# A change to a kernel

A Trainium2 kernel in raw Bass. Each change is traced through the code before it is run; then its result is given, and at the end why.

## The inputs

From the reference program:

~~~python
kernel_name = 'mk_flamingo_gated_d1_seqx_r4_c88f54'
~~~

The reference program's inputs, by name, type and shape:

~~~text
x: float32 [32, 112, 256]
ctx_1024: float32 [32, 375, 256]
g_xattn: float32 [1]
g_ffn: float32 [1]
L0_xattn_Wq: float32 [256, 256]
L0_xattn_bq: float32 [256]
L0_xattn_Wk: float32 [256, 256]
L0_xattn_bk: float32 [256]
L0_xattn_Wv: float32 [256, 256]
L0_xattn_bv: float32 [256]
L0_xattn_Wo: float32 [256, 256]
L0_xattn_bo: float32 [256]
L0_xattn_w1: float32 [64, 3]
L0_xattn_b1: float32 [64]
L0_xattn_w2: float32 [64, 64]
L0_xattn_b2: float32 [64]
L0_xattn_w3: float32 [1, 64]
L0_xattn_b3: float32 [1]
L0_ffn_w_gate: float32 [1024, 256]
L0_ffn_w_up: float32 [1024, 256]
L0_ffn_w_down: float32 [256, 1024]
~~~

## The kernel

This version passes the check below. Parts that the changes do not touch are left out, as marked.

~~~python
import math
from contextlib import ExitStack
import concourse.bass as bass
from concourse import mybir
F32 = mybir.dt.float32
BF16 = mybir.dt.bfloat16
ALU = mybir.AluOpType
ACT = mybir.ActivationFunctionType
AX = mybir.AxisListType
B, SQ, SK, D = 32, 112, 375, 256
H, DK = 16, 16
P = 128
C = D // P
# ... lines 14 to 19 left out
F = 1024
FC = F // P
# ... lines 22 to 37 left out
K_AHEAD = 2
Q_AHEAD = 2
V_LAG = 2
BACK = 26
O_LAG = 4
P_LAG = 5
LN_GROUPS = [(0, 1), (1, 4), (4, 10)]
HOMED = 4
LN2 = math.log(2.0)
TILES = B * SQ // P
GROUP = 2
# ... lines 49 to 58 stand in the diff
def gated_block(nc, x_d, ctx_d, cst, out_d):
    qbounce = nc.dram_tensor("qbounce", (KRING, PARTS, DK * H, SQ), BF16).ap()
    x2_d = nc.dram_tensor("x2_dram", (B, SQ, D), F32).ap()
    x2_rows = x2_d.rearrange("b s d -> (b s) d")
    out_rows = out_d.rearrange("b s d -> (b s) d")
    es = ExitStack()
    with es:
        def sb(name, shape, dt=F32):
            return es.enter_context(nc.sbuf_tensor(name, shape, dt))
        def ps(name, shape, dt=F32):
            return es.enter_context(nc.psum_tensor(name, shape, dt))
        def sem(name):
            return es.enter_context(nc.semaphore(name))
        wq, wk, wv, wo = (sb(f"w{n}_sb", [P, C, D]) for n in "qkvo")
        bq, bk = sb("bq_sb", [P, C]), sb("bk_sb", [P, C])
        bv, bo = sb("bv_sb", [P, D]), sb("bo_sb", [P, D])
# ... lines 75 to 78 left out
        ident, identb = sb("ident_sb", [P, P]), sb("identb_sb", [P, P], BF16)
# ... lines 80 to 83 left out
        xn, xnt = sb("xn", [SQ, D]), sb("xnt", [P, C, SQ])
# ... lines 85 to 104 left out
        rl, on, onn, ong = sb("rl", [SQ, H]), sb("on", [SQ, D]), sb("onn", [SQ, D]), sb("ong", [SQ, D])
        ot = sb("ot", [P, C, SQ])
        xa, xm, x2 = sb("xa", [SQ, 2, D]), sb("xm", [SQ, 2, D]), sb("x2", [SQ, 2, D])
        xt = sb("xt", [P, 2, D])
# ... lines 109 to 112 left out
        def x_row(b):
            return x_in_pt[:, b * D:(b + 1) * D]
        FW = D * F // P
# ... lines 116 to 121 left out
        st2, mv2 = sb("st2", [P, TILES, 6]), sb("mv2", [P, TILES, 2])
        rstd2, vpe2, less_half = sb("rstd2", [P, TILES]), vpe, sb("less_half", [P, 1])
        xmax, xsc, xinv = sb("xmax", [P, TILES]), sb("xsc", [P, TILES]), sb("xinv", [P, TILES])
        xneg = xinv
        gsc, usc = sb("gsc", [P, TILES]), sb("usc", [P, TILES])
        hmax, hrec, hinv, ysc = sb("hmax", [P, TILES]), sb("hrec", [P, TILES]), sb("hinv", [P, TILES]), sb("ysc", [P, TILES])
        xl = ctxt[:, 2:4].rearrange("p i c k -> p (i c k)")[:, 0:2 * GROUP * D].rearrange("p (i g d) -> p i g d", i=2, g=GROUP)
        fxn = ex[:, :, :].rearrange("p a k -> p (a k)")[:, 0:2 * GROUP * D].rearrange("p (i g d) -> p i g d", i=2, g=GROUP)
        fxq = qp[:, :, :, :, :].rearrange("p i r c q -> p (i r c q)")[:, 0:2 * GROUP * D].rearrange("p (i g d) -> p i g d", i=2, g=GROUP)
# ... lines 131 to 133 left out
        room_at = [0]
        def roomy(ring, elements, bf16=False):
            first = room_at[0]
            each = elements // 2 if bf16 else elements
            room_at[0] = first + ring * each
            view = room.ap().bitcast(BF16) if bf16 else room.ap()
            scale = 2 if bf16 else 1
            return [view[:, scale * (first + i * each):scale * (first + (i + 1) * each)] for i in range(ring)]
        sg, hhf = roomy(2, F), roomy(HHRING, F + FLOOR)
        hh = [v[:, 0:F] for v in hhf]
# ... lines 144 to 150 stand in the diff
            return [slice(0, F // 2), slice(F // 2, F)] if n == TILES - 1 else [slice(0, F)]
        def step_of(n):
            return n // GROUP if n < TILES - GROUP else n - (TILES - GROUP) // GROUP
        def in_step(j):
# ... lines 155 to 160 stand in the diff
        def need(k):
            return (P * k + P - 1) // SQ
        def xqt(k):
            slot = k % (GROUP * TAILED)
            home, at = (in_kp, slot) if slot < 17 else (in_kf, slot - 17) if slot < EARLY_TILES else (in_ctx, slot - EARLY_TILES)
            return home[:, at * D:(at + 1) * D].rearrange("p (c r) -> p c r", c=C)
        p_s = [ps(f"p_s{i}", [P, 2, 512]) for i in range(2)]
        p_t = [ps(f"p_t{i}", [P, 512]) for i in range(2)]
        p_o = ps("p_o", [P, 512])
        p_m = ps("p_m", [P, 512])
        RIDE, RIDE_H, RIDE_G = SK, H // 4 * SQ, H // 4 * SQ + 2 * H
        ride = [p_s[i][:, :, RIDE:RIDE + SQ] for i in range(2)]
# ... lines 173 to 181 left out
        tail_ride = p_s[0][:, 1, 0:C * SQ].rearrange("p (c q) -> p c q", c=C)
        p_g, p_u = p_s[0], p_s[1]
        p_y = [p_o, p_m]
        def st_home(r, i):
            return p_s[1][:, i, :] if r + BACK >= TAIL and r % 2 == 1 else p_t[i][:, :]
        def ride_of(t, m5):
            return last_ride if m5 == B - 1 else tail_ride if t >= TAIL else ride[t % 2]
        def p_xq(i):
            home = p_s[0].ap().bitcast(BF16).rearrange("p b k -> p (b k)") if i < EARLY_GROUPS else p_t[1].ap().bitcast(BF16)
            return home[:, 0:GROUP * D].rearrange("p (g c r) -> p g c r", g=GROUP, c=C)
# ... lines 192 to 209 left out
        s_qd = sem("s_q_in_dram")
        s_s, s_max, s_e1, s_bn = sem("s_scores"), sem("s_max"), sem("s_exp1"), sem("s_bn")
        s_mp, s_mpx, s_mt, s_mtc, s_mrow = sem("s_m_split"), sem("s_m_chain"), sem("s_m_transposed"), sem("s_m_copied"), sem("s_m_rows")
        s_feat, s_fx, s_fr = sem("s_feats"), sem("s_feat_chain"), sem("s_feat_recip")
        s_h1, s_g1, s_h2, s_g2, s_h3, s_lt, s_ltx, s_c = (sem(f"s_mlp_{i}") for i in ("h1", "g1", "h2", "g2", "h3", "logt", "clip", "c"))
        s_st, s_e2, s_pv, s_oc = sem("s_scores_t"), sem("s_exp2"), sem("s_pv"), sem("s_o_copied")
        s_ob, s_rl, s_on, s_onx, s_ong = (sem(f"s_o_{i}") for i in ("back", "recip", "normed", "guard_chain", "guarded"))
        s_ott, s_otc, s_op, s_xb, s_x2 = sem("s_ot"), sem("s_ot_copied"), sem("s_o_projected"), sem("s_xb"), sem("s_x2")
        s_wl = [sem(f"s_f_weights{i}") for i in range(3)]
        s_gfl, s_abs, s_tot, s_tn, s_scl, s_fw = (sem(f"s_f_{i}") for i in (
# ... lines 220 to 238 stand in the diff
        WRAW_AT, ABS_AT, TOT_AT, VA_AT = (6, 1, 3), ((13, 14), (9, 10), (11, 12)), 15, (20, 25, 26)
# ... lines 240 to 245 stand in the diff
        FIRST_STACK, X2_AT = -10, -8
        REST_VAR, REST_SQRT, REST_RSTD = 6 * SLOTS + 6, 6 * SLOTS + 7, 7 * SLOTS + 1
        def ln_group(x):
            return next(i for i, (first, end) in enumerate(LN_GROUPS) if first <= x < end)
        def pair_at(t, lag):
            j, off = divmod(t - PAIR_AT - lag, 3)
            return j if off == 0 and 0 <= j < PAIRS else None
        def count(per_batch, n, extra=0):
            return per_batch * n + extra
        def ring_count(per_use, n, ring):
            return per_use * (n // ring + 1)
# ... lines 257 to 282 left out
        def pair_of(n):
            return n % 2 == 0 and 2 <= n <= B
        def roomy_row(n):
            return pair_of(n) and n < B
        def queries_at(n):
            return 0 if roomy_row(n - 1) else 1
        def turned(t):
            n, p = divmod(t, SLOTS)
            x = n + 1 + Q_AHEAD if p == 7 and pair_of(n) else n + Q_AHEAD if p == 0 and not pair_of(n - 1) else B
            return x if 0 <= x < B else None
# ... lines 293 to 299 stand in the diff
            return SLOTS * n + 5 if n > B - 2 else SLOTS * (n + n % 2) + 7
        def stat_load_slot(b):
            return SLOTS * (b + P_LAG + 1) + 6 if b + P_LAG + 2 > B - 2 else SLOTS * (b + P_LAG + 2)
        def group_at(t, lag):
            i, odd = divmod(t - X_AT - lag, 2)
            return i if odd == 0 and 0 <= i < TAILED else None
        def timeline(slot, tile):
            for t in range(-SLOTS * K_AHEAD, SLOTS * (B + P_LAG + 1) + 7):
                slot(t)
                if t in BETWEEN:
                    tile(BETWEEN[t])
            for s in range(len(BETWEEN), TILES + Y_LAG + 3):
# ... lines 312 to 314 left out
        def _(sp):
# ... lines 316 to 321 left out
            def load_x(i):
                first, end = LN_GROUPS[i]
                sp.dma_start(x_in_pt[:, first * D:end * D].rearrange("s (b d) -> s b d", d=D), x_d[first:end].rearrange("b s d -> s b d")).then_inc(s_xs[i], 16)
# ... lines 325 to 342 left out
                    dst = kst[0][i * DK:(i + 1) * DK].rearrange("d (h c) k -> d h c k", c=C)[:, :, 0, 0:SK]
                    sp.dma_start(dst, kp[:, 0, 0, part, :]).then_inc(s_kst[0], 16)
            def stack_k(f, c):
                sp.wait_ge(s_kp2, count(2, f, c + 1))
                for i, part in enumerate(K_STACK):
                    dst = kst[f % KRING][i * DK:(i + 1) * DK].rearrange("d (h c) k -> d h c k", c=C)[:, :, c, 0:SK]
                    sp.dma_start(dst, kp[:, f % 2, c, part, :]).then_inc(s_kst[f % KRING], 16)
            def bounce_q(f):
                sp.wait_ge(s_qp2, count(1, f, 1))
                sp.dma_start(qbounce[f % KRING].rearrange("r (p c) q -> p r (c q)", c=C),
# ... lines 353 to 359 stand in the diff
            def slot(t):
                n, p = divmod(t, SLOTS)
                f = n + 2
                if p == 1 and 0 <= n and n + 3 < B:
                    if n + 3 >= CRING:
                        sp.wait_ge(s_vmm, count(3, n + 3 - CRING, 3))
                    load_ctx(n + 3)
                if p == 3 and 0 <= n - 1 < B:
                    b = n - 1
                    sp.wait_ge(s_mtc, count(1, b, 1))
# ... lines 370 to 407 left out
                for k in range(TILES):
                    if t == stat_load_slot(need(k)):
                        sp.wait_ge(s_x2d[need(k) % 2], ring_count(16, need(k), 2))
                        if k >= 2:
                            sp.wait_ge(s_bn2, count(1, k - 2, 1))
                        else:
                            sp.wait_ge(s_pbn, PAIRS)
                        sp.dma_start(xt[:, k % 2, :], x2_rows[P * k:P * (k + 1)]).then_inc(s_xl2[k % 2], 16)
                i = group_at(t, -3)
                if i is not None:
                    if i == 0:
                        sp.wait_ge(s_vmm, count(3, 27, 3))
# ... lines 420 to 448 stand in the diff
            pool.wait_ge(s_prp, PRP_ONES)
            nc.gpsimd.memset(stacks[0:MROW + PARTS, :, :, SK:SKP].rearrange("p i h k -> p (i h) k"), 0.0).then_inc(s_prp, 1)
            pool.wait_ge(s_prp, PRP_ONES + 1)
            nc.gpsimd.memset(room[MROW:MROW + PARTS, 0:H * SKP // 2], TWO_ONES).then_inc(s_prp, 1)
# ... lines 453 to 459 stand in the diff
                    pool.wait_ge(s_kp2, 2)
                if b >= 2:
                    pool.wait_ge(s_kst[(b - 2) % KRING], ring_count(192, b - 2, KRING))
                hi, mid, lo = (kp[:, b % 2, c, i] for i in range(PARTS))
                done = count(6, b, 3 * c) if b == 0 else count(6, b, 3 * c - 3)
                nc.gpsimd.tensor_scalar(hi, kf[:, c], 1.0, 0.0, ALU.mult, ALU.add).then_inc(s_kx, 1)
                pool.wait_ge(s_kx, done + 1)
                nc.gpsimd.tensor_tensor(kf[:, c], kf[:, c], hi, ALU.subtract).then_inc(s_kx, 1)
                pool.wait_ge(s_kx, done + 2)
                nc.gpsimd.tensor_scalar(mid, kf[:, c], 1.0, 0.0, ALU.mult, ALU.add).then_inc(s_kx, 1)
                pool.wait_ge(s_kx, done + 3)
                nc.gpsimd.tensor_tensor(lo, kf[:, c], mid, ALU.subtract).then_inc(s_kp2, 1)
            def split_q(b):
# ... lines 473 to 477 left out
                nc.gpsimd.tensor_scalar(hi, qf[:, :, :], 1.0, 0.0, ALU.mult, ALU.add).then_inc(s_qx, 1)
# ... lines 479 to 482 left out
                nc.gpsimd.tensor_scalar(mid, qf[:, :, :], 1.0, 0.0, ALU.mult, ALU.add).then_inc(s_qx, 1)
# ... lines 484 to 486 left out
            def slot(t):
                n, p = divmod(t, SLOTS)
                m, m5 = n - O_LAG, n - P_LAG
                if p == 0 and 0 <= n - 1 < B:
# ... lines 491 to 495 left out
                    nc.gpsimd.tensor_scalar(nmp[:, 0], src, 1.0, 0.0, ALU.mult, ALU.add).then_inc(s_mpx, 1)
# ... lines 497 to 499 left out
                    nc.gpsimd.tensor_scalar(nmp[:, 1], nmr[:, :], 1.0, 0.0, ALU.mult, ALU.add).then_inc(s_mpx, 1)
# ... lines 501 to 510 left out
                if p == 1 and 0 <= m5 < B:
# ... lines 512 to 515 left out
                    pool.wait_ge(s_xm[m5 % 2], ring_count(16, m5, 2))
                    nc.gpsimd.tensor_tensor(xm[:, m5 % 2, :], xm[:, m5 % 2, :], bo[0:SQ, :], ALU.add).then_inc(s_xb, 1)
                if p == 3 and 0 < n + Q_AHEAD < B:
                    split_q(n + Q_AHEAD)
                if p == 2 and pair_of(n):
# ... lines 521 to 530 left out
                    nc.gpsimd.tensor_scalar(fe[:, :], me, even / odd, 0.0, ALU.mult, ALU.add).then_inc(s_fx, 1)
                    nc.gpsimd.tensor_tensor(fb[:, :], me, mo, ALU.subtract).then_inc(s_fx, 1)
                    upto(1)
                    nc.gpsimd.tensor_tensor(fa[:, :], fe[:, :], mo, ALU.add).then_inc(s_fx, 1)
                    upto(3)
                    nc.gpsimd.tensor_scalar(fe[:, :], fb[:, :], even * odd / SK, 0.0, ALU.mult, ALU.add).then_inc(s_fx, 1)
                    nc.gpsimd.tensor_tensor(fc[:, :], ve, vo, ALU.add).then_inc(s_fx, 1)
                    nc.gpsimd.tensor_tensor(prod[:, :, :], sumq[:, t0:t0 + 2, :], sumk[:, t0:t0 + 2, :], ALU.mult).then_inc(s_fx, 1)
                    upto(4)
                    nc.gpsimd.tensor_tensor(fe[:, :], fe[:, :], fb[:, :], ALU.mult).then_inc(s_fx, 1)
                    upto(6)
                    nc.gpsimd.tensor_tensor(prodm[:, :, :, :], prod[:, :, :].unsqueeze(2).to_broadcast([P, 2, HG, C]),
                                            hmask[:, :].unsqueeze(1).unsqueeze(3).to_broadcast([P, 2, HG, C]), ALU.mult).then_inc(s_fx, 1)
                    upto(7)
                    nc.gpsimd.tensor_tensor(fc[:, :], fc[:, :], fe[:, :], ALU.add).then_inc(s_fx, 1)
                if p == 4 and pair_of(n):
                    j = n // 2
                    pool.wait_ge(s_fr, j)
                    nc.gpsimd.tensor_tensor(fd[:, :], fa[:, :], fa[:, :], ALU.mult).then_inc(s_feat, 1)
                    pool.wait_ge(s_feat, 2 * j - 1)
                    pool.wait_ge(s_fx, 9 * j)
                    nc.gpsimd.tensor_tensor(fd[:, :], fd[:, :], fc[:, :], ALU.mult).then_inc(s_feat, 1)
                if (p == 5 and n >= 0 or t == X2_AT) and 1 < n + 3 < B:
# ... lines 554 to 556 left out
                    if x >= HOMED:
                        pool.wait_ge(s_xa[x % 2], ring_count(16, x - HOMED, 2))
                    nc.gpsimd.tensor_scalar(xn[:, :], xa[:, x % 2, :] if x >= HOMED else x_row(x), mv[:, x, 0:1], rstd[:, x:x + 1], ALU.subtract, ALU.mult).then_inc(s_xn, 1)
                if p == 4 and 0 <= n + K_AHEAD < B:
                    split_k(n + K_AHEAD, 0)
                if p == 7 and 0 <= m < B:
# ... lines 563 to 568 left out
                    nc.gpsimd.tensor_tensor(ong[:, :], onn[:, :], on[:, :], ALU.add).then_inc(s_ong, 1)
                if t == 13:
                    pool.wait_ge(s_w, 16 * WEIGHTS)
                    pool.wait_ge(s_pra, 1)
                    nc.gpsimd.tensor_scalar(bo[:, :], bo[:, :], tg[:, 0:1], 0.0, ALU.mult, ALU.add).then_inc(s_smallw, 1)
                    for j, s in enumerate((1.0 / (SQ * SK), -1.0 / SQ, 1.0 / (SQ * (SK - 1.0) * (SK // 2) ** 2))):
                        nc.gpsimd.tensor_scalar(w1b[:, j], w1b[:, j], s, 0.0, ALU.mult, ALU.add).then_inc(s_smallw, 1)
                for h in range(2):
                    if t == SCALE_AT[0][h]:
                        pool.wait_ge(s_tn, TN_SCALE)
                        nc.gpsimd.tensor_scalar(wraw[0][:, in_half(h)], wraw[0][:, in_half(h)], wscale[:, 0:1], ROUND, ALU.mult, ALU.add).then_inc(s_sc0, 1)
                if t == UNCLIPPED_AT[2][1]:
                    pool.wait_ge(s_scl, 4)
                    nc.gpsimd.tensor_scalar(wq8[2][:, in_half(1)], wraw[2][:, in_half(1)], 1.0, -ROUND, ALU.mult, ALU.add).then_inc(s_raw2, 1)
# ... lines 583 to 592 left out
                    pool.wait_ge(s_raw, 5)
                    pool.wait_ge(s_raw2, 1)
                    nc.gpsimd.tensor_scalar(wq8[i][:, in_half(h)], wq8[i][:, in_half(h)], 1.0, -1.0, ALU.min, ALU.max).then_inc(s_fw, 1)
                i = group_at(t, 2)
                if i is not None:
                    quant_group(i)
                i = group_at(t, -1)
                if i is not None:
                    centre_group(i)
                if t == POW_AT:
                    inverse_roots(0, EARLY_TILES, 0)
# ... lines 604 to 622 stand in the diff
                pool.wait_ge(s_gr, count(1, i, 1))
                if i == 0:
                    pool.wait_ge(s_qd, 16 * B)
                if i >= 2:
                    pool.wait_ge(s_gt, count(1, i - 2, 1))
                nc.gpsimd.tensor_scalar(fxq[:, i % 2], fxn[:, i % 2], 1.0, -ROUND, ALU.mult, ALU.add).then_inc(s_gq, 1)
# ... lines 629 to 635 stand in the diff
                    if n == in_step(j)[0]:
                        first, end = n, n + len(in_step(j))
                        pool.wait_ge(s_hmx, end)
                        if j == 0:
                            pool.wait_ge(s_tn, TN_TGD)
                        nc.gpsimd.tensor_scalar(ysc[:, first:end], hmax[:, first:end], tgd[:, 0:1], 1.0 / 127.0, ALU.mult, ALU.mult).then_inc(s_ysc, 1)
                    k = n + 1
                    if on_pool(k):
                        pool.wait_ge(s_hinv, count(1, step_of(k), 1))
                        if k >= HRING:
                            pool.wait_ge(s_hq, count(1, k - HRING, 1))
                        nc.gpsimd.tensor_scalar(hr[k % HRING], hh[k % HHRING], hinv[:, k:k + 1], ROUND, ALU.mult, ALU.add).then_inc(s_hrp, 1)
                    pool.wait_ge(*rounded(n))
                    if n >= HRING:
                        pool.wait_ge(s_ht[n % HRING], ring_count(16, n - HRING, HRING))
                    half = halves(n)[0]
                    nc.gpsimd.tensor_scalar(hq[n % HRING][:, half], hr[n % HRING][:, half], 1.0, -ROUND, ALU.mult, ALU.add).then_inc(s_hq, 1)
# ... lines 653 to 662 stand in the diff
                    inverse_roots(EARLY_TILES, TILES, 1)
                if s in LATE_AT:
                    centre_group(LATE_AT[s])
            timeline(slot, tile)
        @block.vector
        def _(dve):
            steps = [0]
            def chain(ins, done, at):
                steps[0] += 1
                ins.then_inc(done, 1)
                dve.wait_ge(done, at)
            def ln_stats(i):
# ... lines 675 to 682 left out
                chain(nc.vector.tensor_scalar(vpe[0:SQ, first:end], mv[:, first:end, 1], EPS, None, ALU.add), s_ln, count(4, i, 3))
# ... lines 684 to 689 left out
            nc.vector.tensor_scalar(xn[:, :], x_row(0), mv[:, 0, 0:1], rstd[:, 0:1], ALU.subtract, ALU.mult).then_inc(s_xn, 1)
            dve.wait_ge(s_wq, 32)
            chain(nc.vector.tensor_scalar(wq[:, :, :], wq[:, :, :], 0.25, None, ALU.mult), s_pre, 1)
            chain(nc.vector.tensor_scalar(bq[:, :], bq[:, :], 0.25, None, ALU.mult), s_pre, WQ)
# ... lines 694 to 708 left out
            def setup(t):
# ... lines 710 to 714 left out
                if t == -14:
# ... lines 716 to 719 left out
                    nc.vector.tensor_scalar(xn[:, :], x_row(1), mv[:, 1, 0:1], rstd[:, 1:2], ALU.subtract, ALU.mult).then_inc(s_xn, 1)
                if t == -6:
                    dve.wait_ge(s_k, 16)
                    chain(nc.vector.tensor_copy(identb[:, :], ident[:, :]), s_pre, IDB)
                j = pair_at(t, PAIR_BN - PAIR_AT)
                if j is not None:
                    b = LN_REST + 2 * j
                    dve.wait_ge(s_xp[j % len(passing)], ring_count(16, j, len(passing)))
# ... lines 728 to 737 left out
                if t == REST_VAR:
                    dve.wait_ge(s_pag, PAIRS)
                    nc.vector.tensor_scalar(vpe[0:SQ, LN_REST:B], mv[:, LN_REST:B, 1], EPS, None, ALU.add).then_inc(s_ln, 1)
# ... lines 741 to 743 left out
            def slot(t):
                n, p = divmod(t, SLOTS)
                m, m5 = n - O_LAG, n - P_LAG
                def copy_v(b, ch):
# ... lines 748 to 752 left out
                    nc.vector.tensor_tensor(va[b % VRING][0:KEYS[ch], ch, :, 0:DK], p_m[0:KEYS[ch], 0:D].rearrange("k (h d) -> k h d", d=DK),
                                            bv[0:KEYS[ch], :].rearrange("k (h d) -> k h d", d=DK), ALU.add).then_inc(s_vc, 1)
# ... lines 755 to 761 left out
                if p == queries_at(n) + 1 and 0 <= n + Q_AHEAD < B:
# ... lines 763 to 766 left out
                    nc.vector.tensor_tensor(qf[:, :, :], p_m[:, 0:C * SQ].rearrange("p (c q) -> p c q", c=C),
                                            bq[:, :].unsqueeze(2).to_broadcast([P, C, SQ]), ALU.add).then_inc(s_qc, 1)
                    dve.wait_ge(s_qc, count(1, b, 1))
                    nc.vector.tensor_reduce(sumq[:, b % SRING, :], qf[:, :, :], axis=AX.X, op=ALU.add).then_inc(s_qs, 1)
                if p == 4 and 0 <= m5 < B:
                    dve.wait_ge(s_op, count(1, m5, 1))
                    dve.wait_ge(s_xb, count(1, m5, 1))
                    if m5 >= 2:
                        dve.wait_ge(s_x2d[m5 % 2], ring_count(16, m5 - 2, 2))
                    nc.vector.scalar_tensor_tensor(out=x2[:, m5 % 2, :], in0=p_m[0:SQ, 0:D], scalar=tg[0:SQ, 0:1], in1=xm[:, m5 % 2, :],
                                                   op0=ALU.mult, op1=ALU.add).then_inc(s_x2, 1)
                if p == 6 and 0 <= m < B:
# ... lines 779 to 784 left out
                    nc.vector.tensor_tensor(on[:, :].rearrange("q (h d) -> q h d", d=DK), ob[:, :, 0:DK],
                                            rl[:, :].unsqueeze(2).to_broadcast([SQ, H, DK]), ALU.mult).then_inc(s_on, 1)
# ... lines 787 to 809 left out
                if 0 <= t < SLOTS * B:
                    nc.vector.tensor_reduce(nm[:, n % RING, 2 * p:2 * p + 2], p_s[t % 2][0:SQ, :, 0:SK], axis=AX.X, op=ALU.max,
                                            negate=True).then_inc(s_max, 1)
                now = [k for k in range(TILES) if t == stat_slot(need(k))]
                for k in now:
                    dve.wait_ge(s_xl2[k % 2], ring_count(16, k, 2))
# ... lines 816 to 818 left out
                for k in now:
                    dve.wait_ge(s_bn2, k + 1)
                    nc.vector.bn_aggr(mv2[:, k], st2[:, k]).then_inc(s_ag, 1)
                setup(t)
                if t == TOT_AT:
                    dve.wait_ge(s_tot, 1)
                    nc.vector.tensor_scalar(wtot[:, :], p_t[0][:, 0:3], 1.0 / (D * F), None, ALU.mult).then_inc(s_tn, 1)
# ... lines 826 to 830 left out
                    nc.vector.tensor_tensor(tgd[:, :], tgf[:, :], wtot[:, 2:3], ALU.mult).then_inc(s_tn, 1)
# ... lines 832 to 840 left out
                    rows_scale(0, EARLY_TILES, 0)
            def rows_var(first, end, j):
                dve.wait_ge(s_ag, end)
                nc.vector.tensor_scalar(vpe2[:, first:end], mv2[:, first:end, 1], EPS, None, ALU.add).then_inc(s_ln2, 1)
            def rows_scale(first, end, j):
                dve.wait_ge(s_pw2, j + 1)
                dve.wait_ge(s_gx, count(3, end // GROUP))
                nc.vector.tensor_tensor(rstd2[:, first:end], rstd2[:, first:end], xsc[:, first:end], ALU.mult).then_inc(s_ln2, 1)
                dve.wait_ge(s_ln2, count(2, j, 2))
                nc.vector.tensor_scalar(gsc[:, first:end], rstd2[:, first:end], wtot[:, 0:1], None, ALU.mult).then_inc(s_gs, 1)
# ... lines 851 to 857 stand in the diff
                dve.wait_ge(s_gx, count(3, i, 2))
                nc.vector.reciprocal(xinv[:, of], xsc[:, of]).then_inc(s_gx, 1)
                if i < TAILED:
                    dve.wait_ge(s_gx, count(3, i, 3))
                    for g in range(GROUP):
                        k = GROUP * i + g
                        last = nc.vector.tensor_scalar(fxn[:, i % 2, g], fxn[:, i % 2, g], xinv[:, k:k + 1], ROUND, ALU.mult, ALU.add)
                    last.then_inc(s_gr, 1)
            def copy_group(i):
                dve.wait_ge(s_gt, count(1, i, 1))
                if i == EARLY_GROUPS:
                    dve.wait_ge(s_vmm, 3 * B)
                if i == 0:
                    dve.wait_ge(s_kp2, count(2, B - 1, 2))
                    for b in (B - 2, B - 1):
                        dve.wait_ge(s_kst[b % KRING], ring_count(192, b, KRING))
# ... lines 874 to 879 left out
            def tile(s):
                if s == LATE_POW_AT:
                    rows_var(EARLY_TILES, TILES, 1)
                if s == RSTD_LATE:
                    rows_scale(EARLY_TILES, TILES, 1)
                if s - 6 in LATE_AT:
                    copy_group(LATE_AT[s - 6])
                n = s
                if 0 <= n < TILES:
                    dve.wait_ge(s_sg, count(1, n, 1))
                    dve.wait_ge(s_u, count(1, n, 1))
                    dve.wait_ge(s_gs, 4 if n >= EARLY_TILES else 2)
                    if n >= HHRING:
                        dve.wait_ge(*rounded(n - HHRING))
                    nc.vector.scalar_tensor_tensor(out=hh[n % HHRING].rearrange("p (b k) -> p b k", b=2), in0=p_u[:, :, :], scalar=usc[:, n:n + 1],
# ... lines 895 to 901 stand in the diff
                        first, end = in_step(j)[0], n + 1
                        dve.wait_ge(s_hmx, count(1, n, 1))
                        nc.vector.reciprocal(hrec[:, first:end], hmax[:, first:end]).then_inc(s_hrec, 1)
                if s - 1 in LATE_AT:
                    x_group(LATE_AT[s - 1])
                n = s - Y_LAG - 1
# ... lines 908 to 918 stand in the diff
                    half = halves(n)[1]
# ... lines 920 to 925 stand in the diff
            def load_w(dst, name, done):
                act.dma_start(dst[:, :, :], cst[name].rearrange("(c p) o -> p c o", p=P)).then_inc(done, 16)
            def load(dst, name, done):
                act.dma_start(dst[:, :], cst[name]).then_inc(done, 16)
            def root(first, end):
                nc.scalar.activation(sdev[0:SQ, first:end], vpe[0:SQ, first:end], ACT.Sqrt).then_inc(s_lnq, 1)
            def stack_first():
                act.wait_ge(s_prp, PRP_ONES + 1)
                for i, part in sorted(enumerate(K_STACK), key=lambda s: s[1]):
                    if i == part:
# ... lines 936 to 946 left out
            def slot(t):
# ... lines 948 to 1009 left out
                if p == 2 and 0 <= n - 1 < B:
# ... lines 1011 to 1014 left out
                    nc.scalar.copy(nmt[:, :], t_m).then_inc(s_mtc, 1)
                if p == 4 and 0 <= m < B:
# ... lines 1017 to 1019 left out
                    nc.scalar.copy(oa[:, :, :], o_acc).then_inc(s_oc, 1)
# ... lines 1021 to 1034 left out
                if 0 <= t - 1 < SLOTS * B:
# ... lines 1036 to 1039 left out
                    for i in range(2):
                        h = 2 * pe_ + i
                        nc.scalar.activation(ex[0:SQ, 2 * ((t - 1) % 2) + i, :], p_s[(t - 1) % 2][0:SQ, i, 0:SK], ACT.Exp,
# ... lines 1043 to 1074 left out
            def tile(s):
                n = s - Y_LAG - 1
                if 0 <= n < TILES - ON_DVE:
                    act.wait_ge(s_y, count(1, n, 1))
                    act.wait_ge(s_ysc, count(1, step_of(n), 1))
                    if n >= 2:
                        act.wait_ge(s_yo, count(1, n - 2, 1))
                    nc.scalar.activation(ty[n % 2], p_y[n % 2][:, 0:D], ACT.Copy, scale=ysc[:, n:n + 1]).then_inc(s_yc, 1)
                n = s
                if 0 <= n < TILES:
                    act.wait_ge(s_g, count(1, n, 1))
                    act.wait_ge(s_gs, 4 if n >= EARLY_TILES else 2)
                    if n >= 2:
                        act.wait_ge(s_h, count(1, n - 2, 1))
                    nc.scalar.activation(sg[n % 2].rearrange("p (b k) -> p b k", b=2), p_g[:, :, :], ACT.Silu, scale=gsc[:, n:n + 1]).then_inc(s_sg, 1)
                n = s - 2
                if 0 <= n < TILES and n == in_step(step_of(n))[0]:
                    j, end = step_of(n), n + len(in_step(step_of(n)))
                    act.wait_ge(s_hrec, count(1, j, 1))
                    nc.scalar.activation(hinv[:, n:end], hrec[:, n:end], ACT.Copy, scale=127.0).then_inc(s_hinv, 1)
                if 0 <= n < TILES and not on_pool(n):
                    act.wait_ge(s_hinv, count(1, step_of(n), 1))
                    if n >= HRING:
# ... lines 1098 to 1103 stand in the diff
        @block.tensor
        def _(pe):
            pe.wait_ge(s_prp, PRP_ONES)
            for _ in range(12):
                nc.tensor.matmul(p_t[0][:, 0:P], ones, ones, start=True, stop=True)
            def take(piece, n):
                free = before(piece, n)
                if free is not None:
                    pe.wait_ge(*free)
            def first_key(f, c):
                if f == 0 and c == 0:
# ... lines 1115 to 1122 left out
            def slot(t):
# ... lines 1124 to 1140 left out
                if 0 <= t < SLOTS * B and p == 0:
                    pe.wait_ge(s_kst[n % KRING], ring_count(192, n, KRING))
                    pe.wait_ge(s_qst[n % KRING], ring_count(48, n, KRING))
                for i in range(2):
# ... lines 1145 to 1155 left out
                    if 0 <= t < SLOTS * B:
                        h = 2 * p + i
                        scores = mm(p_s[t % 2][0:SQ, i, 0:SK], qst[n % KRING][0:STACK, h, :], kst[n % KRING][0:STACK, h, 0:SK], start=True, stop=True)
# ... lines 1159 to 1204 left out
                if p == 1 and 0 <= n - 1 < B:
# ... lines 1206 to 1210 left out
                    nc.tensor.transpose(t_m, nmp[:, :, :].rearrange("q r h -> q (r h)"), identb[0:SQ, 0:SQ]).then_inc(s_mt, 1)
# ... lines 1212 to 1223 left out
                def value(ch, v, row):
# ... lines 1225 to 1227 left out
                    for k in range(C):
                        last = mm(p_m[0:KEYS[ch], 0:D], ctxt[:, v % CRING, k, ch * KR:ch * KR + KEYS[ch]], wv[:, k, :], start=(k == 0), stop=(k == C - 1))
# ... lines 1230 to 1232 left out
                if p == 3 and active("OP", n):
                    take("OP", n)
                    pe.wait_ge(s_otc, count(1, m5, 1))
                    for k in range(C):
                        last = mm(p_m[0:SQ, 0:D], ot[:, k, :], wo[:, k, :], start=(k == 0), stop=(k == C - 1))
# ... lines 1238 to 1240 left out
                if p in (2, 4) and f >= FIRST and active("K0", n):
                    c = (p - 2) // 2
                    take(f"K{c}", n)
                    if c == 0:
                        pe.wait_ge(s_ctx[f % CRING], ring_count(16, f, CRING))
# ... lines 1246 to 1290 left out
            def transpose_group(i):
# ... lines 1292 to 1294 left out
                for g in range(GROUP):
                    for c in range(C):
                        last = nc.tensor.transpose(p_xq(i)[:, g, c, :], fxq[:, i % 2, g, c * P:(c + 1) * P], identb[:, :])
                last.then_inc(s_gt, 1)
            def product(dst, wm, n):
                for hf in range(2):
                    for k in range(C):
                        last = nc.tensor.matmul(dst[:, hf, :], xqt(n)[:, k, :], wq8[wm][:, k * F + hf * 512:k * F + (hf + 1) * 512],
                                                start=(k == 0), stop=(k == C - 1))
                return last
            def tile(s):
                n = s
                if 0 <= n < TILES:
# ... lines 1308 to 1311 left out
                        pe.wait_ge(s_fw, 6)
                    else:
                        pe.wait_ge(s_sg, count(1, n))
                    product(p_g, 0, n).then_inc(s_g, 1)
                n = s
                if 0 <= n < TILES:
                    if n == 0:
                        pe.wait_ge(s_e2, 2 * SLOTS * B)
                    else:
                        pe.wait_ge(s_h, count(1, n))
# ... lines 1322 to 1328 stand in the diff
                        pe.wait_ge(s_x2, B)
                    else:
                        pe.wait_ge(s_yo if n - 2 >= TILES - ON_DVE else s_yc, count(1, n - 2, 1))
# ... lines 1332 to 1337 stand in the diff
                    for _ in range(IDLE[s]):
                        nc.tensor.matmul(p_u[:, 0, :], identb[:, :], wq8[0][:, 0:512], start=True, stop=True)
                if s - 5 in LATE_AT:
                    if LATE_AT[s - 5] == TAILED:
                        pe.wait_ge(s_otc, B)
                    transpose_group(LATE_AT[s - 5])
            timeline(slot, tile)
def kernel(x, ctx_1024, g_xattn, g_ffn, L0_xattn_Wq, L0_xattn_bq, L0_xattn_Wk, L0_xattn_bk, L0_xattn_Wv, L0_xattn_bv,
           L0_xattn_Wo, L0_xattn_bo, L0_xattn_w1, L0_xattn_b1, L0_xattn_w2, L0_xattn_b2, L0_xattn_w3, L0_xattn_b3,
           L0_ffn_w_gate, L0_ffn_w_up, L0_ffn_w_down):
# ... lines 1348 to 1353 left out
    def by_tile(w):
        w = np.asarray(w)
        return w.reshape(HG, C, DK, -1).transpose(1, 2, 0, 3).reshape(D, -1)
# ... lines 1357 to 1372 left out
    out = nc.dram_tensor("out_dram", (B, SQ, D), F32, kind="ExternalOutput").ap()
    gated_block(nc, aps.pop("x"), aps.pop("ctxt"), aps, out)
    return run(nc, [arrays], core_ids=[0]).results[0]["out_dram"]
~~~

## The check

Each version is built for the chip and then run in the instruction-level simulator with its race detector on. The run must end, and the outputs must be finite and agree with the reference within bounds. A version can fail by a data race, a semaphore race, a deadlock, NaN or inf, wrong values, a read of memory that it has not written, or a refusal by the build. The simulator fills memory that was never written with NaN and refuses most reads of bytes that still belong to an earlier tile. The race detector takes semaphore waits and drains, with what follows from them, as order. Queue order serves between TensorE's matmuls and transposes, except in the row-tile case below; on another engine it does not order a compute instruction's write after an earlier compute instruction's read, whatever the distance. It also counts as data races, when nothing orders them, two engines on one PSUM bank and 32-partition quadrant, reads included; two matmuls from different row tiles of one tiling mode into one bank and quadrant; and two Pool instructions in which different Q7 cores both read or both write the same 16 partitions, the cores being counted from each operand's start partition. A wait on an engine's compute instruction covers its earlier compute instructions. Most reads of SBUF or PSUM bytes last written under another tensor's name are refused, padding included.

## Change 1, to the kernel above

~~~diff
--- before.py
+++ after.py
@@ -49,10 +49,12 @@
 EARLY_TILES = 22
 EARLY_GROUPS = EARLY_TILES // GROUP
 TAILED = EARLY_GROUPS + 1
-HRING, XRING, X_LAG, T_LAG, Y_LAG, YRING = 4, 8, 2, 3, 6, 4
+HRING, XRING, X_LAG, T_LAG, Y_LAG = 4, 12, 0, 3, 6
+TURNED_ON_PE = 2
+FLIGHTS = 6
 HHRING = 4
 FLOOR = 8
-ON_DVE = 7
+ON_DVE = 6
 XSC_MIN = 1e-5 * math.sqrt(EPS)
 GROUPS = TILES // GROUP
 TAIL = SLOTS * B + 2
@@ -144,7 +146,7 @@
         floors = room[:, 2 * F:2 * F + HHRING * (F + FLOOR)].rearrange("p (i k) -> p i k", i=HHRING)[:, :, F:F + FLOOR]
         hr = roomy(HRING, F)
         hq, hqt = roomy(HRING, F, True), roomy(HRING, F, True)
-        ty, yo, xr = roomy(2, D), roomy(YRING, D), roomy(XRING, D)
+        ty, xr = roomy(2, D), roomy(XRING, D)
         def in_half(h):
             return slice(h * FW // 2, (h + 1) * FW // 2)
         def halves(n):
@@ -155,6 +157,10 @@
             return [n for n in range(TILES) if step_of(n) == j]
         def on_pool(n):
             return n % 4 == 3 and n < TILES - ON_DVE
+        def on_pe(n):
+            return n >= TILES - TURNED_ON_PE
+        def turned_bank(n):
+            return p_s[0].ap().bitcast(BF16).rearrange("p b k -> p (b k)")[:, n % 2 * F:(n % 2 + 1) * F]
         def rounded(n):
             mine = len([k for k in range(n + 1) if on_pool(k) == on_pool(n)])
             return (s_hrp if on_pool(n) else s_hr), mine
@@ -220,19 +226,19 @@
             "gate_loaded", "abs_sums", "total", "totals_chain", "scaled", "levels"))
         s_xl2 = [sem(f"s_f_stat_tile{i}") for i in range(2)]
         s_sc0, s_raw, s_raw2, s_smallw = sem("s_f_scaled_by_pool"), sem("s_f_unclipped"), sem("s_f_unclipped_by_pool"), sem("s_setup_weights")
-        s_neg, s_cen = sem("s_f_means_negated"), sem("s_f_x_centred")
+        s_cen = sem("s_f_x_centred")
         s_bn2, s_ln2, s_pw2 = sem("s_f_bn"), sem("s_f_ln"), sem("s_f_inverse_roots")
-        s_exponent = sem("s_f_exponent")
         s_gl = [sem(f"s_f_x_group{i}") for i in range(2)]
         s_ag, s_gx, s_gr, s_gq, s_gt, s_gc, s_gs = (sem(f"s_f_x_{i}") for i in ("means", "chain", "rounded", "quant", "transposed", "copied", "scales"))
         s_g, s_u, s_sg, s_h, s_hmx, s_hrec, s_hinv, s_hr, s_hq = (sem(f"s_f_{i}") for i in (
             "gated", "up", "silu", "h", "hmax", "hrecip", "hinverse", "hround", "hquant"))
-        s_hrp, s_floor = sem("s_f_hround_by_pool"), sem("s_f_floors")
+        s_hrp, s_fill = sem("s_f_hround_by_pool"), sem("s_f_constants")
         s_ht = [sem(f"s_f_ht{i}") for i in range(HRING)]
-        s_hd = sem("s_f_last_clip")
+        s_hd = sem("s_f_last_clip_then_turned_copied")
         s_y, s_ysc, s_yc, s_yo = (sem(f"s_f_{i}") for i in ("down", "yscale", "y_scaled", "y"))
-        s_xr = [sem(f"s_f_residual{i}") for i in range(XRING)]
-        s_out = [sem(f"s_f_out{i}") for i in range(YRING)]
+        s_xr = [sem(f"s_f_residual{i}") for i in range(FLIGHTS)]
+        s_out = [sem(f"s_f_out{i}") for i in range(FLIGHTS)]
+        s_tp, s_tpa = sem("s_f_turned_by_pe"), sem("s_f_turned_copied_by_act")
         WEIGHTS = 11
         PRP_ONES, PRP_ROWS, PRP_LN2, PRP_VA = 1, 3, 4, 4 + VRING
         WQ, IDB, TGBO, W1B = 2, 3, 1, 4
@@ -240,6 +246,7 @@
         SCALE_AT, UNCLIPPED_AT, CLIP_ROWS = ((17, 19), (16, 17), (20, 21)), ((25, 26), (18, 19), (24, 24)), 6
         PAIR_AT, PAIR_BN, PAIR_AGGR, ROWS_AT = 2, 10, 11, 9
         TN_TOT, TN_SCALE, TN_TGD = 2, 3, 4
+        FILL_EXPONENT, FILL_FLOORS = 1, 2
         LN_DONE = 4 * len(LN_GROUPS)
         LN_VPE, LN_ALL = LN_DONE + 1, LN_DONE + 2
         LN_AT, LN_SQRT_AT, LN_RSTD_AT = (None, -16, -6), (None, -13, -4), (None, None, -4)
@@ -293,7 +300,7 @@
         BETWEEN = {SLOTS * (B + 3) + 4: 0, SLOTS * (B + 3) + 6: 1, SLOTS * (B + 3) + 7: 2, SLOTS * (B + 4) + 1: 3, SLOTS * (B + 4) + 2: 4, SLOTS * (B + 4) + 5: 5, SLOTS * (B + 5) + 4: 6, SLOTS * (B + 6) + 4: 7}
         X_AT, LATE_POW_AT = TAIL, 9
         VAR_AT, POW_AT, RSTD_AT, RSTD_LATE = SLOTS * B + 6, SLOTS * B + 7, SLOTS * (B + 3) + 2, 18
-        IDLE = {TILES: 2, TILES + 3: 1}
+        IDLE = {TILES: 2}
         LATE_AT = {10: TAILED, 13: TAILED + 1}
         def stat_slot(b):
             n = b + P_LAG + 2
@@ -353,7 +360,7 @@
                              qp[:, f % 2].rearrange("p r c q -> p r (c q)")).then_inc(s_qd, 16)
             def load_group(i):
                 if i >= 2:
-                    sp.wait_ge(s_cen, count(1, i - 2, 1))
+                    sp.wait_ge(s_cen, count(2, i - 2, 2))
                 for g in range(GROUP):
                     k = GROUP * i + g
                     sp.dma_start(xl[:, i % 2, g, :], x2_rows[P * k:P * (k + 1)]).then_inc(s_gl[i % 2], 16)
@@ -420,29 +427,31 @@
                     load_group(i)
             def tile(s):
                 n = s - T_LAG
-                if 0 <= n < TILES:
+                if 0 <= n < TILES and not on_pe(n):
                     sp.wait_ge(s_hq, count(1, n, 1))
-                    if n == TILES - 1:
-                        sp.wait_ge(s_hd, 1)
                     if n >= HRING:
                         sp.wait_ge(s_y, count(1, n - HRING, 1))
                     sp.dma_start_transpose(hqt[n % HRING].rearrange("p (k r) -> p k r", k=FC), hq[n % HRING]).then_inc(s_ht[n % HRING], 16)
                 n = s - Y_LAG - 2
                 if 0 <= n < TILES:
                     sp.wait_ge(s_yo, count(1, n, 1))
-                    sp.dma_start(out_rows[P * n:P * (n + 1)], yo[n % YRING]).then_inc(s_out[n % YRING], 16)
+                    if n >= FLIGHTS:
+                        sp.wait_ge(s_out[n % FLIGHTS], ring_count(16, n - FLIGHTS, FLIGHTS))
+                    sp.dma_start(out_rows[P * n:P * (n + 1)], xr[n % XRING]).then_inc(s_out[n % FLIGHTS], 16)
                 n = s - X_LAG
                 if 0 <= n < TILES:
                     if n == 0:
                         sp.wait_ge(s_st, 2 * SLOTS * B)
                     if n >= XRING:
-                        sp.wait_ge(s_yo, count(1, n - XRING, 1))
-                    sp.dma_start(xr[n % XRING], x2_rows[P * n:P * (n + 1)]).then_inc(s_xr[n % XRING], 16)
+                        sp.wait_ge(s_out[n % FLIGHTS], ring_count(16, n - XRING, FLIGHTS))
+                    if n >= FLIGHTS:
+                        sp.wait_ge(s_xr[n % FLIGHTS], ring_count(16, n - FLIGHTS, FLIGHTS))
+                    sp.dma_start(xr[n % XRING], x2_rows[P * n:P * (n + 1)]).then_inc(s_xr[n % FLIGHTS], 16)
                 if s + 1 in LATE_AT:
                     load_group(LATE_AT[s + 1])
             timeline(slot, tile)
-            for i in range(YRING):
-                sp.wait_ge(s_out[i], 16 * (TILES // YRING))
+            for i in range(FLIGHTS):
+                sp.wait_ge(s_out[i], 16 * len(range(i, TILES, FLIGHTS)))
         @block.gpsimd
         def _(pool):
             nc.gpsimd.memset(ones, 1.0).then_inc(s_prp, 1)
@@ -453,7 +462,7 @@
             pool.wait_ge(s_prp, PRP_ROWS)
             nc.gpsimd.memset(ln2[:, :], LN2).then_inc(s_prp, 1)
             pool.wait_ge(s_prp, PRP_LN2)
-            nc.gpsimd.memset(less_half[:, :], -0.5).then_inc(s_exponent, 1)
+            nc.gpsimd.memset(less_half[:, :], -0.5).then_inc(s_fill, 1)
             def split_k(b, c):
                 pool.wait_ge(s_kc, count(2, b, c + 1))
                 if b == 1 and c == 0:
@@ -604,19 +613,19 @@
             def centre_group(i):
                 of = slice(GROUP * i, GROUP * (i + 1))
                 pool.wait_ge(s_ag, GROUP * (i + 1))
-                nc.gpsimd.tensor_scalar(xneg[:, of], mv2[:, of, 0], -1.0, 0.0, ALU.mult, ALU.add).then_inc(s_neg, 1)
+                nc.gpsimd.tensor_scalar(xneg[:, of], mv2[:, of, 0], -1.0, 0.0, ALU.mult, ALU.add).then_inc(s_cen, 1)
                 pool.wait_ge(s_gl[i % 2], ring_count(16 * GROUP, i, 2))
                 if i == 0:
                     pool.wait_ge(s_bn, SLOTS * B)
                 if i >= 2:
                     pool.wait_ge(s_gq, count(1, i - 2, 1))
-                pool.wait_ge(s_neg, count(1, i, 1))
+                pool.wait_ge(s_cen, count(2, i, 1))
                 for g in range(GROUP):
                     k = GROUP * i + g
                     last = nc.gpsimd.tensor_scalar(fxn[:, i % 2, g], xl[:, i % 2, g], xneg[:, k:k + 1], 1.0, ALU.add, ALU.mult)
                 last.then_inc(s_cen, 1)
             def inverse_roots(first, end, j):
-                pool.wait_ge(s_exponent, 1)
+                pool.wait_ge(s_fill, FILL_EXPONENT)
                 pool.wait_ge(s_ln2, count(2, j, 1))
                 nc.gpsimd.tensor_tensor(rstd2[:, first:end], vpe2[:, first:end], less_half[:, 0:1].to_broadcast([P, end - first]), ALU.pow).then_inc(s_pw2, 1)
             def quant_group(i):
@@ -629,7 +638,7 @@
             def tile(s):
                 if s == 0:
                     pool.wait_ge(s_e2, 2 * SLOTS * B)
-                    nc.gpsimd.memset(floors, 1e-5).then_inc(s_floor, 1)
+                    nc.gpsimd.memset(floors, 1e-5).then_inc(s_fill, 1)
                 n = s - 2
                 if 0 <= n < TILES:
                     j = step_of(n)
@@ -653,10 +662,8 @@
                 n = s - Y_LAG - 1
                 if 0 <= n < TILES - ON_DVE:
                     pool.wait_ge(s_yc, count(1, n, 1))
-                    pool.wait_ge(s_xr[n % XRING], ring_count(16, n, XRING))
-                    if n >= YRING:
-                        pool.wait_ge(s_out[n % YRING], ring_count(16, n - YRING, YRING))
-                    nc.gpsimd.tensor_tensor(yo[n % YRING], ty[n % 2], xr[n % XRING], ALU.add).then_inc(s_yo, 1)
+                    pool.wait_ge(s_xr[n % FLIGHTS], ring_count(16, n, FLIGHTS))
+                    nc.gpsimd.tensor_tensor(xr[n % XRING], ty[n % 2], xr[n % XRING], ALU.add).then_inc(s_yo, 1)
                 if s - 3 in LATE_AT:
                     quant_group(LATE_AT[s - 3])
                 if s == LATE_POW_AT:
@@ -851,7 +858,7 @@
                 nc.vector.tensor_scalar(usc[:, first:end], rstd2[:, first:end], wtot[:, 1:2], None, ALU.mult).then_inc(s_gs, 1)
             def x_group(i):
                 of = slice(GROUP * i, GROUP * (i + 1))
-                dve.wait_ge(s_cen, count(1, i, 1))
+                dve.wait_ge(s_cen, count(2, i, 2))
                 nc.vector.tensor_reduce(xmax[:, of], fxn[:, i % 2], axis=AX.X, op=ALU.max, apply_absolute_value=True).then_inc(s_gx, 1)
                 dve.wait_ge(s_gx, count(3, i, 1))
                 nc.vector.tensor_scalar(xsc[:, of], xmax[:, of], XSC_MIN, 1.0 / 127.0, ALU.max, ALU.mult).then_inc(s_gx, 1)
@@ -895,7 +902,7 @@
                                                    in1=sg[n % 2].rearrange("p (b k) -> p b k", b=2), op0=ALU.mult, op1=ALU.mult).then_inc(s_h, 1)
                     dve.wait_ge(s_h, count(1, n, 1))
                     if n == 0:
-                        dve.wait_ge(s_floor, 1)
+                        dve.wait_ge(s_fill, FILL_FLOORS)
                     nc.vector.tensor_reduce(hmax[:, n:n + 1], hhf[n % HHRING][:, 0:F + 1], axis=AX.X, op=ALU.max, apply_absolute_value=True).then_inc(s_hmx, 1)
                     j = step_of(n)
                     if n == in_step(j)[-1]:
@@ -908,11 +915,10 @@
                 if TILES - ON_DVE <= n < TILES:
                     dve.wait_ge(s_y, count(1, n, 1))
                     dve.wait_ge(s_ysc, count(1, step_of(n), 1))
-                    dve.wait_ge(s_xr[n % XRING], ring_count(16, n, XRING))
-                    dve.wait_ge(s_out[n % YRING], ring_count(16, n - YRING, YRING))
+                    dve.wait_ge(s_xr[n % FLIGHTS], ring_count(16, n, FLIGHTS))
                     if n == TILES - ON_DVE:
                         dve.wait_ge(s_yo, count(1, n))
-                    nc.vector.scalar_tensor_tensor(out=yo[n % YRING], in0=p_y[n % 2][:, 0:D], scalar=ysc[:, n:n + 1],
+                    nc.vector.scalar_tensor_tensor(out=xr[n % XRING], in0=p_y[n % 2][:, 0:D], scalar=ysc[:, n:n + 1],
                                                    in1=xr[n % XRING], op0=ALU.mult, op1=ALU.add).then_inc(s_yo, 1)
                 n = s - 2
                 if n == TILES - 1:
@@ -920,6 +926,11 @@
                     dve.wait_ge(s_hr, rounded(n)[1] + 1)
                     dve.wait_ge(s_ht[n % HRING], ring_count(16, n - HRING, HRING))
                     nc.vector.tensor_scalar(hq[n % HRING][:, half], hr[n % HRING][:, half], 1.0, -ROUND, ALU.mult, ALU.add).then_inc(s_hd, 1)
+                n = s - T_LAG
+                if 0 <= n < TILES and on_pe(n):
+                    dve.wait_ge(s_tp, count(1, n - (TILES - TURNED_ON_PE), 1))
+                    dve.wait_ge(s_y, count(1, n - HRING, 1))
+                    nc.vector.tensor_copy(hqt[n % HRING][:, F // 2:F], turned_bank(n)[:, F // 2:F]).then_inc(s_hd, 1)
             timeline(slot, tile)
         @block.scalar
         def _(act):
@@ -1098,6 +1109,11 @@
                         act.wait_ge(s_hq, count(1, n - HRING, 1))
                     for half in halves(n):
                         nc.scalar.activation(hr[n % HRING][:, half], hh[n % HHRING][:, half], ACT.Copy, scale=hinv[:, n:n + 1], bias=ROUND).then_inc(s_hr, 1)
+                n = s - T_LAG
+                if 0 <= n < TILES and on_pe(n):
+                    act.wait_ge(s_tp, count(1, n - (TILES - TURNED_ON_PE), 1))
+                    act.wait_ge(s_y, count(1, n - HRING, 1))
+                    nc.scalar.copy(hqt[n % HRING][:, 0:F // 2], turned_bank(n)[:, 0:F // 2]).then_inc(s_tpa, 1)
                 if s - 2 in LATE_AT:
                     round_group(LATE_AT[s - 2])
             timeline(slot, tile)
@@ -1322,7 +1338,11 @@
                     product(p_u, 1, n).then_inc(s_u, 1)
                 n = s - Y_LAG
                 if 0 <= n < TILES:
-                    pe.wait_ge(s_ht[n % HRING], ring_count(16, n, HRING))
+                    if on_pe(n):
+                        pe.wait_ge(s_tpa, count(1, n - (TILES - TURNED_ON_PE), 1))
+                        pe.wait_ge(s_hd, count(1, n - (TILES - TURNED_ON_PE), 2))
+                    else:
+                        pe.wait_ge(s_ht[n % HRING], ring_count(16, n, HRING))
                     if n == 0:
                         pe.wait_ge(s_oc, B)
                     elif n == 1:
@@ -1332,6 +1352,15 @@
                     for k in range(FC):
                         last = nc.tensor.matmul(p_y[n % 2][:, 0:D], hqt[n % HRING][:, k * P:(k + 1) * P], wq8[2][:, k * D:(k + 1) * D], start=(k == 0), stop=(k == FC - 1))
                     last.then_inc(s_y, 1)
+                n = s - T_LAG
+                if 0 <= n < TILES and on_pe(n):
+                    pe.wait_ge(s_sg, TILES)
+                    pe.wait_ge(s_hq, count(1, n, 1))
+                    for k in range(FC):
+                        if n == TILES - 1 and k == FC // 2:
+                            pe.wait_ge(s_hd, 1)
+                        last = nc.tensor.transpose(turned_bank(n)[:, k * P:(k + 1) * P], hq[n % HRING][:, k * P:(k + 1) * P], identb[:, :])
+                    last.then_inc(s_tp, 1)
                 if s in IDLE:
                     if s == TILES:
                         pe.wait_ge(s_h, TILES)
~~~

### Trace

1. The diff, in order.
- Constants: XRING 8→12, X_LAG 2→0, YRING removed, ON_DVE 7→6, TURNED_ON_PE=2 and FLIGHTS=6 added.
- `room`: `yo` is dropped and `xr` grows to 12 pieces.
- New `on_pe(n)` and `turned_bank(n)`, the latter a bf16 view of `p_s[0]`.
- Semaphores: `s_neg` merges into `s_cen`, `s_exponent` and `s_floor` into `s_fill`; `s_xr` and `s_out` have 6 each; `s_tp` and `s_tpa` are new; `s_hd` also counts copies.
- IDLE loses its entry at TILES+3.
- SP: no DMA transpose for `on_pe` tiles, output from `xr`, new ring waits.
- Pool: in-place residual add, and the merged counts.
- DVE: in-place residual result, a copy of the right half of `turned_bank`.
- ACT: a copy of the left half.
- PE: transposes into `turned_bank`, and new waits before `p_y`.

2. Space in `room`. TILES = 32·112/128 = 28. Before, `yo`+`xr` took 4·256+8·256 = 3072 words; now `xr` takes 12·256 = 3072. The end of the layout does not move. `xr[0..3]` sit where `yo` was, and load 0 comes at s=0. Does it hit live stack data? It follows `sp.wait_ge(s_st, 2 * SLOTS * B)`, meaning every score transpose has finished, and a wait on PE covers its earlier matmuls. The full layout of `room` is in omitted lines; the printed lines show no later reader.

3. `xr` loads. n=0 to 5 wait for no ring. n=6 waits `s_xr[0]` ≥ 16. n=12 waits `s_out[0]` ≥ ring_count(16,0,6)=16 and `s_xr[0]` ≥ 32. n=27 waits `s_out[3]` ≥ 16·(15//6+1)=48, from outputs 3, 9, 15, and `s_xr[3]` ≥ 16·(21//6+1)=64, from loads 3, 9, 15, 21. Output 15 is issued at s=23, load 27 at s=27. Can a second DMA on one semaphore fill an early count? Load n+6 is issued only after load n reached its full count, and output n likewise waits for output n-6. One DMA per semaphore is in flight, which is what the Trainium skill's DMA page asks.

4. Output and drain. Output n waits `s_yo` ≥ n+1. Pool raises it for n=0..21; DVE's first, n=22, waits `count(1, n)`=22, so the two sources are ordered. The last waits are 16·5 for i=0..3 and 16·4 for i=4,5, matching 28 outputs. The in-place add reads and writes the same elements after `s_xr`. Slot reuse waits for the output DMA, which follows `s_yo`. No gap here.

5. `s_cen`. For group i, `xneg` brings it to 2i+1 and the centring to 2i+2, both on Pool. Pool waits 2i+1, DVE 2i+2, SP for i-2 waits 2(i-2)+2. i=2: SP waits 2, which is group 0 complete. All increments come from one engine in order. `s_fill`: `less_half` gives 1, `floors` gives 2; `inverse_roots` waits 1 and DVE's n=0 waits 2. Both hold.

6. `s_ht` with tiles 26 and 27 skipped. Pool's level write of 26 waits `s_ht[2]` ≥ ring_count(16,22,4)=96, from tiles 2,6,…,22, six transposes. Tile 27 waits `s_ht[3]` ≥ 96 from 3,…,23. Tile 25's transpose on SP is unchanged. The removed `s_hd` wait belonged to tile 27's DMA, now gone.

7. PE transposes. Tile 26 at s=29 waits `s_sg` ≥ 28 and `s_hq` ≥ 27. Tile 27 at s=30 waits `s_hq` ≥ 28, and at k=4 waits `s_hd` ≥ 1, covering the DVE half 512:1024. `p_g` is `p_s[0]`, whose last reader is the Silu counted by `s_sg`. bf16 in and bf16 out with `identb` is a legal transpose, and pairs are aligned. IDLE at s=28 writes `p_s[1]`, elsewhere.

8. Deadlock check. DVE at s=29: result 22 (`s_y` ≥ 23, PE s=28), clip of 27 raising `s_hd` to 1, then `s_tp` ≥ 1 from PE s=29. At s=30 DVE waits `s_tp` ≥ 2; PE's tile 27 needs `s_hd` ≥ 1, already issued earlier on DVE. The y product 26 at s=32 waits `s_tpa` ≥ 1, `s_hd` ≥ 2 and `s_yo` ≥ 25 (DVE s=31). Product 27 waits `s_tpa` ≥ 2, `s_hd` ≥ 3. No cycle. `hqt` reuse: slot 2 waits `s_y` ≥ 23, slot 3 ≥ 24, the right products.

9. PSUM banks of the two copies. `p_s[0]` is [P, 2, 512] fp32: 4096 bytes per partition, two banks. As bf16 it has 2048 elements. `turned_bank(26)` is elements 0:1024, or bytes 0:2048, exactly bank 0; `turned_bank(27)` is exactly bank 1. ACT reads `turned_bank(n)[:, 0:F // 2]`, bytes 0:1024 of the bank. DVE reads `turned_bank(n)[:, F // 2:F]`, bytes 1024:2048 of the same bank, on the same 128 partitions.

10. Does anything order these reads? Both wait `s_tp` ≥ 1 and `s_y` ≥ 23 for tile 26. ACT's copy raises only `s_tpa`, which only PE waits on, before product 26. DVE's raises `s_hd` to 2, again waited on only by PE. The earlier link, DVE's clip waiting on ACT's `s_hr`, orders ACT's rounding of 27 before it, not ACT's following copy. The reverse path through `s_tp` reaches both copies alike. So the reads are unordered, and tile 27 repeats it in bank 1. Disjoint columns do not help: the Trainium skill's PSUM page states that ScalarE and VectorE reading one bank and quadrant together collide, reads against reads included.

11. PE against the readers: transposing 27 into bank 1 while 26 is copied from bank 0 uses another bank. Products go to `p_o`/`p_m`. Those accesses are clean.

12. Weighing: rings, counts and the queue order close. The ACT and DVE copies from one bank have no ordering in any schedule, so the detector should report a PSUM bank conflict at tile 26. Nothing earlier in the printed lines fails first.

Verdict before the run: it fails with a data race (chance of passing: 4 in 100).

### Result

The version failed with a data race.

~~~text
PsumBankConflict: PSUM bank conflict (core 0): DVE READ(p_s0) and the earlier Activation READ(p_s0) both use PSUM bank 0, partitions 0-31, and nothing orders them: the earlier instruction is Activation instruction #1357 and engine DVE is only synchronized with Activation instructions through #1356.
Prior Instruction I-9994 : ACT TensorCopy wait:S[s_f_down]>=23 out=[dt.bfloat16@kst_set+26688:[[36864, 128], [1, 512]]] in=[dt.bfloat16@p_s0_set:[[2048, 128], [1, 512]]]  update:S[s_f_turned_copied_by_act]++1
Current Instruction I-6844 : DVE TensorCopy wait:S[s_f_down]>=23 out=[dt.bfloat16@kst_set+27200:[[36864, 128], [1, 512]]] in=[dt.bfloat16@p_s0_set+512:[[2048, 128], [1, 512]]]  update:S[s_f_last_clip_then_turned_copied]++1
~~~

## Trying a fix

Steps 9 and 10 found this: at tile 26 both copies wait for `s_f_down` >= 23 and read `p_s0` bank 0, ACT's instruction #1357 and DVE's half at offset 512, DVE being synchronized only through #1356. DVE must wait for `s_tpa`; tile 27 needs it too.

~~~diff
--- before.py
+++ after.py
@@ -931,4 +931,5 @@
                     dve.wait_ge(s_tp, count(1, n - (TILES - TURNED_ON_PE), 1))
                     dve.wait_ge(s_y, count(1, n - HRING, 1))
+                    dve.wait_ge(s_tpa, count(1, n - (TILES - TURNED_ON_PE), 1))
                     nc.vector.tensor_copy(hqt[n % HRING][:, F // 2:F], turned_bank(n)[:, F // 2:F]).then_inc(s_hd, 1)
             timeline(slot, tile)
~~~

DVE now waits for `s_tpa` >= 1 at tile 26 and >= 2 at tile 27, so ACT's read of each bank ends first. Tile 27 uses the other bank, so ACT may run ahead. No cycle appears: ACT's copies need `s_tp` and old products, while the clip of 27 precedes DVE's new wait. Counts of `s_hd` and `s_tpa` are unchanged. The remaining risk is a later fault in the last tiles that this conflict hid. Chance of passing: 90 in 100.

The patched version passed the check.

The run confirms that the added wait removes the conflict in both banks, and the check reports no further fault; it was made in the simulator, not on a chip. The patch cures the fault and gives up the overlap of the two copies of one tile. "DVE must wait for `s_tpa`" is too strong: ACT waiting for DVE's copy, or halves in separate banks, would also separate the reads.

## Why change 1 failed

The rule that decides is that ScalarE and VectorE may not read one PSUM bank and quadrant at once. It stands in the check's rules and in the Trainium skill's PSUM page. The page reports `PSUM_COLLISION` and mostly wrong data for such overlapping reads, so a run on a chip could end with that error and wrong values (not run). Before the change, SP's DMA transpose moved tiles 26 and 27 from `hq` to `hqt` within SBUF, so these copies out of PSUM did not exist.

The trace in hindsight. The forecast was right, and for the right cause. Steps 9 and 10 decided the case, and both hold. The result settles that the first conflict is at bank 0, the bank of tile 26. The same conflict for tile 27 in bank 1 was not reported by the failing run, and the added wait orders that pair as well. Step 2 rested in part on the left-out layout of `room`. The patched version keeps the ring, count and residual changes of steps 2 to 6, and it passed the check.

To carry over. When a change splits the evacuation of a PSUM tile between ScalarE and VectorE, work out the bank of each half in bytes. If both halves share a bank and quadrant, look for waits, direct or through another engine, that order one read after the other, since disjoint columns do not separate them.
